# A change to a kernel

A Trainium2 kernel in raw Bass. Each change is traced through the code before it is run; then its result is given, and at the end why.

## The inputs

From the reference program:

~~~python
kernel_name = 'mk_early_fusion_d2_tok_img256_r4_ecc6dc'
~~~

The reference program's inputs, by name, type and shape:

~~~text
x: float32 [8, 1, 1024, 64]
txt: float32 [8, 32, 64]
L0_tok_d_gamma_batched: float32 [1024, 1024]
L0_tok_Wq: float32 [64, 64]
L0_tok_bq: float32 [64]
L0_tok_Wk: float32 [64, 64]
L0_tok_bk: float32 [64]
L0_tok_Wv: float32 [64, 64]
L0_tok_bv: float32 [64]
L0_tok_Wo: float32 [64, 64]
L0_tok_bo: float32 [64]
L0_tok_prelu_a: float32 []
L0_attn_qkv_w: float32 [64, 192]
L0_attn_qkv_b: float32 [192]
L0_attn_proj_w: float32 [64, 64]
L0_attn_proj_b: float32 [64]
L0_attn_rpb_table: float32 [127, 8]
L0_ffn_gate_w: float32 [64, 16]
L0_ffn_gate_b: float32 [16]
L0_ffn_w1: float32 [16, 64, 128]
L0_ffn_b1: float32 [16, 128]
L0_ffn_w2: float32 [16, 128, 64]
L0_ffn_b2: float32 [16, 64]
L0_ffn_gamma: float32 [64]
L0_ffn_beta: float32 [64]
L1_attn_Wq: float32 [64, 64]
L1_attn_Wkv: float32 [128, 64]
L1_attn_Wproj: float32 [64, 64]
L1_attn_bproj: float32 [64]
L1_ffn_ln1_w: float32 [64]
L1_ffn_ln2_w: float32 [64]
L1_ffn_wq: float32 [64, 64]
L1_ffn_wk: float32 [32, 64]
L1_ffn_wv: float32 [32, 64]
L1_ffn_wo: float32 [64, 64]
L1_ffn_router_w: float32 [8, 64]
L1_ffn_w1: float32 [8, 170, 64]
L1_ffn_w2: float32 [8, 64, 170]
L1_ffn_w3: float32 [8, 170, 64]
~~~

## The kernel

This version passes the check below. Parts that the changes do not touch are left out, as marked.

~~~python
from contextlib import ExitStack
import numpy as np
import concourse.bass as bass
from concourse import mybir
F32 = mybir.dt.float32
BF16 = mybir.dt.bfloat16
U32 = mybir.dt.uint32
ALU = mybir.AluOpType
ACT = mybir.ActivationFunctionType
AX = mybir.AxisListType
P = 128
B = 8
TX = 1024
TT = 32
N = TX + TT
C = 64
# ... lines 17 to 19 left out
BANK = 512
# ... lines 21 to 23 left out
ENGINES = ("sp", "pool", "pe", "act", "dve")
class Names:
    def __init__(self, nc, ctx, const, stage):
        self.nc, self.ctx, self.const, self.stage = nc, ctx, const, stage
        self.side = ("left", "right")[const["building"] % 2]
    def sb(self, name, shape, dt=F32):
        return self.ctx.enter_context(self.nc.sbuf_tensor(f"{self.stage}_{name}", shape, dt, side=self.side))
    def sems(self, *names):
        held, made = self.const["held"][self.const["building"]]
        new = [held.enter_context(self.nc.semaphore(f"{self.stage}_{n}")) for n in names]
        made.extend(new)
        return new
    def pool_dma(self, const, n):
        return [const["ctx"].enter_context(self.nc.semaphore(f"{self.stage}_pool_dma{i}")) for i in range(n)]
def enter(eng, const, who):
    no, done = const["no"], const["done"]
# ... lines 40 to 92 left out
    parts = const["early"].get((no + 1, who), {})
# ... lines 94 to 116 left out
def at_least(eng, sem, value):
    if not isinstance(value, int) or value > 0:
        eng.wait_ge(sem, value)
# ... lines 120 to 131 left out
def arrived(eng, sems, b, par, n=1):
# ... lines 133 to 137 left out
    place = {"activate": 1, "y_turn": 2, "x_turn": 1, "q": 3, "k": 5, "v": 6}
    ACC, SIDE = (4, 5), 6
    with ExitStack() as ctx:
        nm = Names(nc, ctx, const, "mix")
# ... lines 142 to 159 left out
        S = dict(zip(names, nm.sems(*names)))
# ... lines 161 to 184 left out
            def load(b, par):
                sp.dma_start(x[:, par, :, :], a["x"][bass.ds(b, 1), 0].rearrange("b (t p) c -> p (b t) c", p=P))\
                    .then_inc(x_in[par], 16)
# ... lines 188 to 333 left out
            def end_rows(b, par):
                act.wait_ge(S["yt_mm"], b + 1)
                at_least(act, S["stored"], b * 16)
                act.activation(res[:, :, :].rearrange("p t c -> p (t c)"), ps[:, SIDE + 1, :], ACT.Identity)\
                    .then_inc(S["res_made"], 1)
# ... lines 339 to 415 left out
def heads_prep(nc, a, const, ps, h_in, qt_d, kt_d, v_d, vt_d):
    H, D = 8, 8
    R = 64
    with ExitStack() as ctx:
        nm = Names(nc, ctx, const, "pre")
        h = nm.sb("h", [P, 2, NT, C])
        bst = nm.sb("bst", [P, NT, 6])
        stats = nm.sb("stats", [P, NT, 2])
# ... lines 424 to 432 left out
        rest = nm.sb("rest", [P, 5, 2, 2 * C])
# ... lines 434 to 453 left out
        def parts(x, m, slot0, n, step=1):
# ... lines 455 to 463 left out
        def load(sp, b, par):
            arrived_rows(sp, b)
            src = h_b[bass.ds(b, 1), :, :]
            sp.dma_start(h[:, par, 0:FULL, :], src[:, 0:TX, :].rearrange("b (t p) c -> p (b t) c", p=P)).then_inc(h_in_s[par], 16)
            for r in (0, TT):
                sp.dma_start(h[r:r + TT, par, FULL, :], src[:, TX:N, :].rearrange("b n c -> (b n) c")).then_inc(h_in_s[par], 16)
# ... lines 470 to 481 left out
        def norm(dve, b, par):
            dve.wait_ge(rstd_made, b + 1)
            at_least(dve, xt_mm, b * 3)
            dve.tensor_tensor(cen[:, :, :], h[:, par, :, :], stats[:, :, 0:1].broadcast_to([P, NT, C]), ALU.subtract)\
                .then_inc(cen_made, 1)
            dve.wait_ge(cen_made, b + 1)
            dve.tensor_tensor(xn[:, :, :], cen[:, :, :], rstd[:, :].unsqueeze(2).broadcast_to([P, NT, C]), ALU.mult)\
                .then_inc(xn_made, 1)
# ... lines 490 to 753 left out
def attend_causal(nc, a, const, ps, qt_d, kt_d, v_d, vt_d, o_d):
    stage = "cau"
# ... lines 756 to 760 left out
    D = 16
    DV = D + 1
    RING, MRING, QT = 4, 3, 3
# ... lines 764 to 779 left out
    NM = len(maxes)
    AHEAD, BETWEEN = 9, 3
# ... lines 782 to 786 left out
        nm = Names(nc, ctx, const, stage)
# ... lines 788 to 803 left out
        stored = nm.pool_dma(const, 2)
# ... lines 805 to 821 left out
        def load(sp, it, u):
            bi, pp = pair_of(it, u)
            if pp == 0:
                arrived_heads(sp, (it * U + u) // PPB)
            for dst, src in ((qT[:, u, :, :], qt_d[bi, pp].rearrange("b w p n -> p (b w) n")),
                             (kT[:, u, :], kt_d[bi, pp].rearrange("b p n -> (b p) n")),
                             (v[:, u, :, :, :], v_d[bi, pp].rearrange("b p (t s d) -> (b p) t s d", t=NT, s=2)),
                             (vt[:, u, :, :], vt_d[bi].rearrange("b p (h d) -> (b p) h d", d=32)[:, 2 * pp:2 * pp + 2, :])):
                sp.dma_start(dst, src).then_inc(loads[u], 16)
# ... lines 831 to 1063 left out
def attend_heads(nc, a, const, ps, qt_d, kt_d, v_d, vt_d, o_d, corner):
    stage = "att"
# ... lines 1066 to 1068 left out
    D = 8
    DV = D + 1
    QT, MRING, PRING = 2, 3, 4
# ... lines 1072 to 1079 left out
    NM = len(maxes)
    AHEAD, BETWEEN = 9, 3
# ... lines 1082 to 1084 left out
    place = [(m - AHEAD if m >= AHEAD else side.index(("max", 2, m))) % MRING for m in range(NM)]
    cut = [len(side) * c // NU for c in range(NU + 1)]
    with ExitStack() as ctx:
        nm = Names(nc, ctx, const, stage)
# ... lines 1089 to 1108 left out
        stored = nm.pool_dma(const, 2)
# ... lines 1110 to 1400 left out
def project(nc, a, const, ps, stage, heads, D, o_d, w_in_d, bias_d, res_d, h_out, least=None):
    NO = o_d.shape[1]
    DV = D + 1
    HR = heads * DV
    OB, RB = 3, 4
    with ExitStack() as ctx:
        nm = Names(nc, ctx, const, stage)
# ... lines 1408 to 1417 left out
        S = dict(zip(("w_in", "b_made", "sum_made", "ot_mm", "den_made", "rden_made", "att_made", "xt_mm", "xt_cp", "y_mm",
                      "hn_made"),
                     nm.sems("w_in", "b_made", "sum_made", "ot_mm", "den_made", "rden_made", "att_made", "xt_mm", "xt_cp",
                             "y_mm", "hn_made")))
        o_in = nm.sems("o_in0", "o_in1", "o_in2")
        res_in = nm.sems("res_in0", "res_in1", "res_in2", "res_in3")
        stored = nm.sems("stored0", "stored1")
        block = const["block"]
        FRONT, XT, Y = (0, 6), 2, 4
        PAIRS = FULL // 2
# ... lines 1428 to 1430 left out
        parts = ((0, C), (C, HR))
        arrived_heads = const["ready_of"][const["building"] - 1]
        def load(eng, b):
            arrived_heads(eng, b)
            at_least(eng, S["sum_made" if NO == 2 else "ot_mm"], b - OB + 1)
            for r0, r1 in parts:
                eng.dma_start(o[r0:r1, b % OB, :, :], o_d[bass.ds(b, 1), :, r0:r1, :].rearrange("b e r n -> r (b e) n"))\
                    .then_inc(o_in[b % OB], 16)
# ... lines 1439 to 1446 left out
        def rows_in(eng, b):
# ... lines 1448 to 1508 left out
        def _(pe):
            enter(pe, const, "pe")
            def front(b, par):
# ... lines 1512 to 1516 left out
                for t in range(NT):
                    src = osum[:, par, t * P:t * P + rows(t)] if NO == 2 else o[:, b % OB, 0, t * P:t * P + rows(t)]
# ... lines 1519 to 1612 left out
MT = 6
MN = MT * P
MK = B * N // MN
EN = MN // 2
def relu_units(nc, a, const, ps, stage, h_in, h_out, gate_w, gate_b, w1_d, b1_d, w2_d, b2_d, wg_d):
    E = 16
    PAIRS = E // 2
    N_PAIRS = MK * PAIRS
    SLOTS, SIDE, ACC = 3, 6, 7
    XN, XT, RING, AHEAD = 4, 3, 6, 4
    place = {"stats": -14, "aggregate": -13, "root": -13, "norm": -12, "t0": -11, "t0_cp": -11, "logits": -10, "top": -10,
             "gap": -9, "exp": -9, "pick": -8, "share": -8, "w_turn": -7, "w_turn_cp": -6, "w_out": -6,
             "sums": 7, "y_turn": 10, "add": 10, "moments": 11, "end_root": 11, "end": 12, "scale": 12}
    FIRST, LAST = -14, N_PAIRS + 5
    uses = sorted([(j * PAIRS + place[n], n, j) for n in ("t0", "logits", "w_turn", "y_turn") for j in range(MK)],
                  key=lambda x: x[0])
    use_no = {(n, j): i for i, (_, n, j) in enumerate(uses)}
    with ExitStack() as ctx:
        nm = Names(nc, ctx, const, stage)
# ... lines 1632 to 1635 left out
        w2 = nm.sb("w2", [P, E, C])
# ... lines 1637 to 1642 left out
        stats = nm.sb("stats", [P, MT, 2])
# ... lines 1644 to 1648 left out
        x1 = nm.sb("x1", [P, XT, EN])
# ... lines 1650 to 1653 left out
        gap = nm.sb("gap", [P, MT, E])
# ... lines 1655 to 1657 left out
        top = nm.sb("top", [P, MT, E])
        tot = nm.sb("tot", [P, 2, MT])
        wt = nm.sb("wt", [P, MT, E])
        wT = nm.sb("wT", [P, 2, EN])
        gate = nm.sb("gate", [P, RING, 2, EN])
        gx = nm.sb("gx", [P, 2, 2, EN])
# ... lines 1664 to 1679 left out
        S = dict(zip(names, nm.sems(*names)))
        h_sem = nm.sems("h_in0", "h_in1")
        gate_sem = nm.sems(*(f"gate_in{i}" for i in range(RING)))
        block = const["block"]
        def halves(s):
            return slice(s * C, (s + 1) * C)
        def at(step, offset):
            j, rest = divmod(step - offset, PAIRS)
            return j if rest == 0 and 0 <= j < MK else None
# ... lines 1689 to 1702 left out
        def load(sp, j, par):
            arrived_rows(sp, ((j + 1) * MN - 1) // N)
            for s in range(2):
                sp.dma_start(tiles_of(h[:, par, :, :], s), rows_of(h_in, j, s)).then_inc(h_sem[par], 16)
# ... lines 1707 to 1723 left out
        def norm(dve, j):
            dve.wait_ge(S["rstd_made"], j + 1)
            dve.wait_ge(S["cen_made"], j + 1)
            if j >= 2:
                dve.wait_ge(S["side_mm"], use_no["t0", j - 2] + 1)
            dve.tensor_tensor(xm[:, j % 2, :, 1:C], cen[:, :, 1:C], rstd[:, :].unsqueeze(2).broadcast_to([P, MT, C - 1]), ALU.mult)\
                .then_inc(S["xm_made"], 1)
# ... lines 1731 to 1748 left out
        def _(sp):
# ... lines 1750 to 1760 left out
            def end_rows(k):
                at_least(sp, S["res_made"], k)
                for s in range(2):
                    sp.dma_start(tiles_of(hb[:, :, :], s), rows_of(h_in, k, s)).then_inc(S["e_in"], 16)
# ... lines 1765 to 1767 left out
                    sp.dma_start(rows_of(h_out, k, s), tiles_of(res[:, :, :], s)).then_inc(S["stored"], 16)
            def gates_out(j):
                sp.wait_ge(S["side_read"], use_no["w_turn", j] + 1)
                at_least(sp, S["gx_made"], (j - 1) * PAIRS)
                sp.dma_start(wg_d[j % 2], wT[0:2 * E, j % 2, :]).then_inc(S["w_out"], 16)
            def gates_in(m):
                j, q = divmod(m, PAIRS)
                sp.wait_ge(S["w_out"], 16 * (j + 1))
                at_least(sp, S["gx_made"], m - RING + 1)
                for s in range(2):
                    src = wg_d[j % 2, s * E + 2 * q:s * E + 2 * q + 2, :].rearrange("e n -> (e n)")
                    sp.dma_start(gate[halves(s), m % RING, :, :].rearrange("p e n -> p (e n)"),
                                 src.rearrange("(o x) -> o x", o=1).broadcast_to([C, 2 * EN])).then_inc(gate_sem[m % RING], 16)
# ... lines 1781 to 1856 left out
        def _(pe):
            enter(pe, const, "pe")
            def side_free(name, j):
                at_least(pe, S["side_read"], use_no[name, j])
# ... lines 1861 to 1867 left out
            def logits(j):
# ... lines 1869 to 1873 left out
            def w_turn(j):
# ... lines 1875 to 1880 left out
            def y_turn(j):
# ... lines 1882 to 1925 left out
        def _(act):
# ... lines 1927 to 1932 left out
            def exp(j):
# ... lines 1934 to 1944 left out
            def sums(j):
# ... lines 1946 to 1962 left out
        def _(dve):
            enter(dve, const, "dve")
            not_early(dve, const, "dve")
            def top_(j):
                dve.wait_ge(S["side_mm"], use_no["logits", j] + 1)
                dve.tensor_copy(lg[:, :, :], ps[:, SIDE, 0:MT * E].rearrange("p (t e) -> p t e", e=E)).then_inc(S["side_read"], 1)
# ... lines 1969 to 1972 left out
            def gap_(j):
# ... lines 1974 to 1979 left out
            SHARES = 7
            def doer(j, count):
                c = [count]
                def done(op):
                    op.then_inc(S["share_made"], 1)
                    c[0] += 1
                    dve.wait_ge(S["share_made"], j * SHARES + c[0])
                return done
            def pick(j):
                dve.wait_ge(S["share_made"], j * SHARES + 1)
                done = doer(j, 1)
# ... lines 1991 to 1998 left out
            def share(j):
                done = doer(j, 5)
# ... lines 2001 to 2006 left out
            def gated(m):
                j = m // PAIRS
                dve.wait_ge(gate_sem[m % RING], 32 * (m // RING + 1))
                if m % PAIRS == 0:
                    dve.wait_ge(S["side_read"], use_no["t0", j] + 1)
                at_least(dve, S["z_mm"], 2 * (m - 2) + 2)
                dve.tensor_tensor(gx[:, m % 2, :, :], x1[:, j % XT, :].unsqueeze(1).broadcast_to([P, 2, EN]),
                                  gate[:, m % RING, :, :], ALU.mult).then_inc(S["gx_made"], 1)
            def add(j):
                dve.wait_ge(S["side_mm"], use_no["y_turn", j] + 1)
                dve.wait_ge(S["xn_made"], j + 1)
                dve.tensor_tensor(y1[:, :, :], ps[:, SIDE, 0:EN].rearrange("p (t c) -> p t c", c=C), xn[:, j % XN, :, :], ALU.add)\
                    .then_inc(S["side_read"], 1)
                dve.wait_ge(S["side_read"], use_no["y_turn", j] + 1)
# ... lines 2021 to 2023 left out
            def moments(j):
# ... lines 2025 to 2029 left out
                dve.tensor_scalar(var2[:, :], stats2[:, :, 1], LN_EPS, None, ALU.add).then_inc(S["var2_made"], 1)
# ... lines 2031 to 2043 left out
            dve.wait_ge(S["iota_set"], 1)
            for step in range(FIRST, LAST):
                if 0 <= step + 2 < N_PAIRS:
                    gated(step + 2)
                side_parts(step, parts)
                if step == N_PAIRS - 2 * PAIRS:
                    early(dve, const, "dve", 0)
                if step == N_PAIRS - PAIRS + 3:
                    early(dve, const, "dve", 1)
# ... lines 2053 to 2060 stand in the diff
    MK = -(-B * N // (2 * EN))
    N_UNITS = MK * UN
    def en(j):
# ... lines 2064 to 2085 stand in the diff
        h = nm.sb("h", [P, 2, MT, C])
        sqr = nm.sb("sqr", [P, MT, C])
        ssum = nm.sb("ssum", [P, MT])
        var = nm.sb("var", [P, MT])
# ... lines 2090 to 2092 left out
        x1 = nm.sb("x1", [P, 2, EN])
# ... lines 2094 to 2097 left out
        gap = nm.sb("gap", [P, MT, E])
        ex = nm.sb("ex", [P, MT, E])
        eq = nm.sb("eq", [P, 2, MT, E])
        mask = nm.sb("mask", [P, MT, E])
        top = nm.sb("top", [P, MT, E])
# ... lines 2103 to 2125 stand in the diff
        def tiles_of(t, j, s):
            return t[:, 0:mt(j), :].rearrange("p (t s) c -> p s t c", s=2)[:, s, :, :]
        def halves(s):
            return slice(s * C, (s + 1) * C)
        def at(step, offset):
            j, rest = divmod(step - offset, UN)
            return j if rest == 0 and 0 <= j < MK else None
# ... lines 2133 to 2140 left out
        def column(n):
            q, i = divmod(n % UN, 3)
            return ((2 * q + i) if i < 2 else E + q) * P
        NROWS = 16
        arrived_rows = const["ready_of"][const["building"] - 1]
        def load(sp, j, par):
            arrived_rows(sp, (j * 2 * EN + 2 * en(j) - 1) // N)
            for s in range(2):
                sp.dma_start(tiles_of(h[:, par, :, :], j, s), rows_of(h_in, j, s)).then_inc(h_sem[par], 16)
        def stats(dve, j):
            dve.wait_ge(S["sqr_made"], j + 1)
            at_least(dve, S["rstd_made"], j)
            dve.tensor_reduce(ssum[:, 0:mt(j)], sqr[:, 0:mt(j), :], AX.X, ALU.add).then_inc(S["sum_made"], 1)
            dve.wait_ge(S["sum_made"], j + 1)
            dve.tensor_scalar(var[:, 0:mt(j)], ssum[:, 0:mt(j)], 1.0 / C, RMS_EPS, ALU.mult, ALU.add).then_inc(S["var_made"], 1)
        def fetch(sp):
            load(sp, 0, 0)
            sp.dma_start(nw[:, :], norm_w.rearrange("(o c) -> o c", o=1).broadcast_to([P, C])).then_inc(S["vec_in"], 16)
            load(sp, 1, 1)
            for r in (0, C):
                sp.dma_start(w13[r:r + C, 0, :], w1_d).then_inc(S["w_in"], 16)
                sp.dma_start(w13[r:r + C, 1, :], w3_d).then_inc(S["w_in"], 16)
        const["early"][const["building"], "dve"] = {2: lambda dve: stats(dve, 0)}
        yield fetch
        @block.sync
# ... lines 2166 to 2175 stand in the diff
                for s in range(2):
                    sp.dma_start(tiles_of(hb[:, :, :], j, s), rows_of(outer, j, s)).then_inc(S["e_in"], 16)
                    sp.dma_start(tiles_of(xb[:, :, :], j, s), rows_of(h_in, j, s)).then_inc(S["e_in"], 16)
            def store(j):
# ... lines 2180 to 2191 stand in the diff
        @block.gpsimd
# ... lines 2193 to 2199 stand in the diff
            tidy(pool, const)
            pool.wait_ge(S["half_set"], 1)
            def norm(j):
# ... lines 2203 to 2205 left out
                pool.tensor_tensor(sqr[:, 0:mt(j), :], h[:, par, 0:mt(j), :], h[:, par, 0:mt(j), :], ALU.mult).then_inc(S["sqr_made"], 1)
                pool.wait_ge(S["var_made"], j + 1)
                pool.tensor_tensor(rstd[:, 0:mt(j)], var[:, 0:mt(j)], half[:, 0:mt(j)], ALU.pow).then_inc(S["rstd_made"], 1)
# ... lines 2209 to 2212 left out
                if j >= 2:
                    pool.wait_ge(S["side_mm"], use_no["t0", j - 2] + 1)
                pool.tensor_tensor(xn[:, par, 0:mt(j), :], cen[:, 0:mt(j), :], nw[:, :].unsqueeze(1).broadcast_to([P, mt(j), C]),
                                   ALU.mult).then_inc(S["xn_made"], 1)
                pool.wait_ge(S["xn_made"], j + 1)
            def rests(j):
                pool.wait_ge(S["e_in"], (j + 1) * 64)
                if j > 0:
                    pool.wait_ge(S["side_read"], use_no["y_turn", j - 1] + 1)
                pool.tensor_tensor(hx[:, 0:mt(j), :], hb[:, 0:mt(j), :], xb[:, 0:mt(j), :], ALU.add).then_inc(S["hx_made"], 1)
# ... lines 2223 to 2232 stand in the diff
                rests(j)
        @block.tensor
        def _(pe):
            enter(pe, const, "pe")
            def side_free(name, j):
                at_least(pe, S["side_read"], use_no[name, j])
            def t0(j):
                pe.wait_ge(S["xn_made"], j + 1)
                side_free("t0", j)
                for t in range(mt(j) // 2):
                    mm = pe.transpose(ps[:, SIDE, t * P:(t + 1) * P],
                                      xn[:, j % 2, 2 * t:2 * t + 2, :].rearrange("p s c -> p (s c)"), const["eye"][:, :])
                mm.then_inc(S["side_mm"], 1)
            def logits(j):
                side_free("logits", j)
                for t in range(mt(j) // 2):
                    mm = pe.matmul(ps[:, SIDE, t * 2 * E:(t + 1) * 2 * E], x1[:, j % 2, t * P:(t + 1) * P],
# ... lines 2250 to 2260 stand in the diff
                side_free("y_turn", j)
# ... lines 2262 to 2309 stand in the diff
                    third(step + 1)
                if 0 <= step + 3 < N_UNITS:
                    first(step + 3)
# ... lines 2313 to 2353 stand in the diff
            enter(dve, const, "dve")
            not_early(dve, const, "dve")
            def made(j, name):
                dve.wait_ge(S[name], j + 1)
            def top_(j):
                dve.wait_ge(S["side_mm"], use_no["logits", j] + 1)
                dve.tensor_copy(lg[:, 0:mt(j), :], ps[:, SIDE, 0:mt(j) * E].rearrange("p (t e) -> p t e", e=E))\
                    .then_inc(S["side_read"], 1)
                dve.wait_ge(S["side_read"], use_no["logits", j] + 1)
                for t in range(mt(j)):
                    st = dve.max(m8[:, t, :], lg[:, t, :])
                st.then_inc(S["max_made"], 1)
            def gap_(j):
                made(j, "max_made")
                dve.tensor_tensor(gap[:, 0:mt(j), :], lg[:, 0:mt(j), :], m8[:, 0:mt(j), 0:1].broadcast_to([P, mt(j), E]), ALU.subtract)\
                    .then_inc(S["gap_made"], 1)
# ... lines 2370 to 2376 stand in the diff
                    op.then_inc(S["share_made"], 1)
                    c[0] += 1
                    dve.wait_ge(S["share_made"], j * SHARES + c[0])
                return done
            def pick(j):
                dve.wait_ge(S["share_made"], j * SHARES + 1)
                done = doer(j, 1)
# ... lines 2384 to 2389 left out
            def probs(j):
                done = doer(j, 4)
                made(j, "exp_made")
                done(dve.tensor_reduce(tot[:, 0, 0:mt(j)], ex[:, 0:mt(j), :], AX.X, ALU.add))
                done(dve.reciprocal(tot[:, 1, 0:mt(j)], tot[:, 0, 0:mt(j)]))
                done(dve.tensor_tensor(prob[:, 0:mt(j), :], ex[:, 0:mt(j), :], tot[:, 1, 0:mt(j)].unsqueeze(2).broadcast_to([P, mt(j), E]), ALU.mult))
                done(dve.tensor_tensor(top[:, 0:mt(j), :], mask[:, 0:mt(j), :], prob[:, 0:mt(j), :], ALU.mult))
            def share(j):
                done = doer(j, 8)
# ... lines 2399 to 2444 stand in the diff
    H, D = 8, 8
    DV = D + 1
    with ExitStack() as ctx:
        nm = Names(nc, ctx, const, "lin")
        h = nm.sb("h", [P, 2, NT, C])
        bst = nm.sb("bst", [P, NT, 6])
        stats = nm.sb("stats", [P, NT, 2])
# ... lines 2452 to 2471 left out
        S = dict(zip(names, nm.sems(*names)))
        S.update(zip(("stored",), nm.pool_dma(const, 1)))
        h_sem = nm.sems("h_in0", "h_in1")
# ... lines 2475 to 2481 left out
        def load(sp, b, par):
            arrived_rows(sp, b)
            bi = bass.ds(b, 1)
            sp.dma_start(h[:, par, 0:FULL, :], h_b[bi, 0:TX, :].rearrange("b (t p) c -> p (b t) c", p=P)).then_inc(h_sem[par], 16)
            sp.dma_start(h[0:TT, par, FULL, :], h_b[bi, TX:N, :].rearrange("b n c -> (b n) c")).then_inc(h_sem[par], 16)
# ... lines 2487 to 2500 left out
        def norm(dve, b, par):
            made(dve, b, "rstd_made")
            at_least(dve, S["xt_mm"], b * 3)
            for t in range(NT):
                dve.tensor_scalar(xn[:, t, :], h[:, par, t, :], stats[:, t, 0:1], rstd[:, t:t + 1], ALU.subtract,
                                  ALU.mult).then_inc(S["xn_made"], 1)
# ... lines 2507 to 2655 left out
def causal_prep(nc, a, const, ps, h_in, u_d, qt_d, kt_d, v_d, vt_d):
    HQ, HK, D = 4, 2, 16
    HR = HQ + HK
    with ExitStack() as ctx:
        nm = Names(nc, ctx, const, "cpr")
        h = nm.sb("h", [P, 2, NT, C])
        bst = nm.sb("bst", [P, NT, 6])
        stats = nm.sb("stats", [P, NT, 2])
# ... lines 2664 to 2693 left out
        S = dict(zip(names, nm.sems(*names)))
# ... lines 2695 to 2701 left out
        XT, QKV, TURN = 0, 2, 5
# ... lines 2703 to 2710 left out
        def slots(x, slot0, n, step=1):
# ... lines 2712 to 2719 left out
        def load(sp, b, par):
            arrived_rows(sp, b)
            bi = bass.ds(b, 1)
            sp.dma_start(h[:, par, 0:FULL, :], h_b[bi, 0:TX, :].rearrange("b (t p) c -> p (b t) c", p=P)).then_inc(h_sem[par], 16)
            for r in (0, TT):
                sp.dma_start(h[r:r + TT, par, FULL, :], h_b[bi, TX:N, :].rearrange("b n c -> (b n) c")).then_inc(h_sem[par], 16)
# ... lines 2726 to 2817 left out
        def _(pe):
# ... lines 2819 to 2843 left out
            def stacks_turn(b):
                pe.wait_ge(S["low_made"], b * 2 + 2)
                for c, (kind, i, _) in enumerate(TURNS):
# ... lines 2847 to 2850 left out
                    if kind is not None:
                        src = qs if kind == "q" else ks
                        for t in range(FULL):
                            mm = pe.transpose(bank[:, t * P:(t + 1) * P], src[:, t, i, :], const["eye16"][:, :])
                    else:
                        for x in range(HR):
                            src, y = (qs, x) if x < HQ else (ks, x - HQ)
# ... lines 2858 to 3048 left out
def _spread(parts, experts_, hidden):
    tiles = -(-hidden // P)
    out = np.zeros((parts, experts_, tiles * P), np.float32)
    for e in range(experts_):
        w = hidden // experts_
        out[:, e, e * w:(e + 1) * w] = 1.0
    return out.reshape(parts * experts_, tiles * P)
def _units(w):
    experts_, rows_, width = w.shape
    whole = w[:, :, :P].transpose(1, 0, 2).reshape(rows_, experts_ * P)
    rest = np.zeros((rows_, experts_, C), np.float32)
    rest[:, :, :width - P] = w[:, :, P:].transpose(1, 0, 2)
    return np.concatenate([whole, rest.reshape(rows_, experts_ * C)], axis=1)
def layout(x):
# ... lines 3063 to 3082 left out
    out["L1_ffn_w1u"] = _units(x["L1_ffn_w1"].transpose(0, 2, 1))
    out["L1_ffn_w3u"] = _units(x["L1_ffn_w3"].transpose(0, 2, 1))
    out["L1_ffn_w2u"] = _units(x["L1_ffn_w2"]).T
    out["L1_attn_WqT"] = x["L1_attn_Wq"].T
    out["L1_attn_WkvT"] = x["L1_attn_Wkv"].T
    out["L1_attn_WprojT"] = x["L1_attn_Wproj"].T
    out["L1_ffn_wqkvT"] = np.concatenate([x["L1_ffn_wq"], x["L1_ffn_wk"], x["L1_ffn_wv"]]).T
# ... lines 3090 to 3096 stand in the diff
    out["block_of"] = block_of.reshape(C, 8, 9)
    return {k: np.ascontiguousarray(v) for k, v in out.items()}
def program(nc, a, out):
    with ExitStack() as ctx:
        ps = ctx.enter_context(nc.psum_tensor("ps", [P, 8, BANK], F32))
        const = {
            "eye": ctx.enter_context(nc.sbuf_tensor("eye", [P, P], F32)),
            "eye16": ctx.enter_context(nc.sbuf_tensor("eye16", [P, P], BF16)),
            "ctx": ctx,
            "passed": ctx.enter_context(nc.semaphore("passed")),
            "tidied": ctx.enter_context(nc.semaphore("tidied")),
            "zeroed": ctx.enter_context(nc.semaphore("cst_zeroed")),
            "made": ctx.enter_context(nc.semaphore("cst_made")),
            "done": {x: ctx.enter_context(nc.semaphore(f"done_{x}")) for x in ENGINES},
            "held": {}, "fetch": {}, "ready_of": {}, "early": {}, "psum_left": {}, "building": 0, "no": 0,
        }
        def dram(name, shape, dt=F32):
            return nc.dram_tensor(name, shape, dt, kind="Internal").ap()
        hid = [dram(f"hidden_{i}", [B * N, C]) for i in range(5)]
        qt_d = dram("qt_d", [B, 4, P, N], BF16)
        kt_d = dram("kt_d", [B, 4, P, N], BF16)
        v_d = dram("v_d", [B, P, 4 * NT * 2 * 9])
        vt_d = dram("vt_d", [B, 64, 8 * 9])
# ... lines 3120 to 3125 stand in the diff
        cv_d = dram("cv_d", [B, 2, P, NT * 64])
        cvt_d = dram("cvt_d", [B, 64, 4 * 32])
        co_d = dram("co_d", [B, 2, 4 * 17, N])
        stages = (
# ... lines 3130 to 3133 left out
            relu_units(nc, a, const, ps, "mo0", hid[1], hid[2], a["L0_ffn_gate_w"], a["L0_ffn_gate_b"], a["L0_ffn_w1s"],
                       a["L0_ffn_b1f"], a["L0_ffn_w2s"], a["L0_ffn_b2"], wg_d),
            linear_attn(nc, a, const, ps, hid[2], l_d),
            project(nc, a, const, ps, "lpr", 8, 8, l_d, a["L1_attn_WprojT"], a["L1_attn_bproj"], hid[2], hid[3], least=1e-6),
            causal_prep(nc, a, const, ps, hid[3], u_d, cqt_d, ckt_d, cv_d, cvt_d),
# ... lines 3139 to 3145 stand in the diff
            const["held"][no] = (ExitStack(), [])
            const["fetch"][no] = next(stages[no])
            if const["fetch"][no] is None:
                del const["fetch"][no]
# ... lines 3150 to 3177 left out
~~~

## The check

Each version is built for the chip and then run in the instruction-level simulator with its race detector on. The run must end, and the outputs must be finite and agree with the reference within bounds. A version can fail by a data race, a semaphore race, a deadlock, NaN or inf, wrong values, a read of memory that it has not written, or a refusal by the build. The simulator fills memory that was never written with NaN and refuses most reads of bytes that still belong to an earlier tile.

## Change 1, to the kernel above

~~~diff
--- before.py
+++ after.py
@@ -2053,8 +2053,8 @@
                 if step == N_PAIRS - PAIRS + 5:
                     early(dve, const, "dve", 2)
         yield ready
-def expert_units(nc, a, const, ps, stage, h_in, outer, h_out, gate_w, norm_w, w1_d, w3_d, w2_d, sel_d):
-    E, EP, E3 = 8, 4, 24
+def expert_units(nc, a, const, ps, stage, h_in, outer, h_out, gate_w, norm_w, w1_d, w3_d, w2_d, wg_d):
+    E, EP = 8, 4
     UN = 3 * EP
     HID = UN * P
     MT, EN = 8, BANK
@@ -2064,22 +2064,20 @@
         return min(EN, (B * N - j * 2 * EN) // 2)
     def mt(j):
         return 2 * en(j) // P
-    Z1, Z3, SIDE, ACC = (0, 2), 4, 6, 7
-    ACT_RING, G_RING, GX = 3, 2, 4
-    place = {"t0": -13, "t0_cp": -10, "logits": -10, "top": -9, "gap": -8, "exp": -6, "pick": -7, "prob": -6, "share": -5,
-             "parts": -4, "w_turn": -4, "w_turn_cp": -1, "stats": -15, "sums": 14, "y_turn": 17, "add": 18}
-    gate_step = [3 * (e // 2) - 3 + e % 2 for e in range(E)]
-    FIRST, LAST = -16, N_UNITS + 7
-    uses = sorted([(j * UN + place[n], n, j) for n in ("t0", "logits", "w_turn", "y_turn") for j in range(MK)]
-                  + [(j * UN + gate_step[e], e, j) for e in range(E) for j in range(MK)], key=lambda x: x[0])
+    Z1_RING, Z3, SIDE, ACC = 3, 4, 6, (3, 7)
+    ACT_RING, G_RING, GATES = 3, 2, 4
+    QUADS = ((0, 0), (1, 1), (0, 1), (1, 0))
+    place = {"t0": -17, "t0_cp": -14, "logits": -14, "top": -13, "gap": -12, "exp": -10, "pick": -11, "prob": -10, "share": -9,
+             "w_turn": -8, "w_turn_cp": -5, "w_out": -5, "stats": -19, "sums": 14, "whole": 12, "y_turn": 17, "add": 18}
+    FIRST, LAST = -20, N_UNITS + 7
+    uses = sorted([(j * UN + place[n], n, j) for n in ("t0", "logits", "w_turn", "y_turn") for j in range(MK)],
+                  key=lambda x: x[0])
     use_no = {(n, j): i for i, (_, n, j) in enumerate(uses)}
     with ExitStack() as ctx:
         nm = Names(nc, ctx, const, stage)
         w13 = nm.sb("w13", [P, 2, HID])
         gw = nm.sb("gw", [P, 2, E])
         w2 = nm.sb("w2", [P, UN, C])
-        sel = nm.sb("sel", [P, E * C], BF16)
-        sone = nm.sb("sone", [P, E * C])
         iota = nm.sb("iota", [P, E])
         nw = nm.sb("nw", [P, C])
         half = nm.sb("half", [P, MT])
@@ -2103,23 +2101,24 @@
         prob = nm.sb("prob", [P, MT, E])
         tot = nm.sb("tot", [P, 5, MT])
         wt = nm.sb("wt", [P, MT, E])
-        wrest = nm.sb("wrest", [P, MT, E])
-        stk = nm.sb("stk", [P, MT, C], BF16)
-        wT = nm.sb("wT", [P, 2, EN], BF16)
-        gx = nm.sb("gx", [P, GX, EN])
+        wT = nm.sb("wT", [2 * E, 2, EN])
+        gate = nm.sb("gate", [P, GATES, 2, EN])
+        gx = nm.sb("gx", [P, 2, 2, EN])
         act1 = nm.sb("act1", [P, ACT_RING, 2, EN])
         g = nm.sb("g", [P, G_RING, 2, EN])
+        y0 = nm.sb("y0", [P, EN])
         y = nm.sb("y", [P, EN])
         hb = nm.sb("hb", [P, MT, C])
         xb = nm.sb("xb", [P, MT, C])
         hx = nm.sb("hx", [P, MT, C])
         res = nm.sb("res", [P, MT, C])
-        names = ("blank", "w_in", "gate_in", "vec_in", "rows_in", "e_in", "iota_set", "half_set", "sel_made",
+        names = ("blank", "w_in", "gate_in", "vec_in", "rows_in", "e_in", "iota_set", "half_set",
                  "sqr_made", "sum_made", "var_made", "rstd_made", "cen_made", "xn_made", "side_mm", "side_read",
-                 "lg_made", "max_made", "gap_made", "exp_made", "share_made", "stk_made", "z1_mm", "z3_mm",
-                 "act_made", "g_made", "acc_mm", "y_cp", "hx_made", "stored")
+                 "lg_made", "max_made", "gap_made", "exp_made", "share_made", "wt_made", "w_out", "gx_made", "z1_mm", "z3_mm",
+                 "act_made", "g_made", "acc_mm", "y0_cp", "y_cp", "hx_made", "stored")
         S = dict(zip(names, nm.sems(*names)))
         h_sem = nm.sems("h_in0", "h_in1")
+        gate_sem = nm.sems(*(f"gates_in{i}" for i in range(GATES)))
         block = const["block"]
         def rows_of(d, j, s):
             return d[bass.ds(j * 2 * EN + s * en(j), en(j)), :].rearrange("(t p) c -> p t c", p=P)
@@ -2166,10 +2165,9 @@
         def _(sp):
             enter(sp, const, "sp")
             first_loads(sp, const)
-            sp.wait_ge(S["blank"], 2)
+            sp.wait_ge(S["blank"], 1)
             for s in range(2):
                 sp.dma_start(gw[halves(s), s, :], gate_w).then_inc(S["gate_in"], 16)
-                sp.dma_start(sone[s * C:s * C + E3, :], sel_d).then_inc(S["gate_in"], 16)
             sp.dma_start(w2[:, :, :], w2_d.rearrange("(i p) c -> p i c", p=P)).then_inc(S["rows_in"], 16)
             def end_rows(j):
                 at_least(sp, S["hx_made"], j)
@@ -2180,12 +2178,33 @@
                 sp.wait_ge(S["side_read"], use_no["y_turn", j] + 1)
                 for s in range(2):
                     sp.dma_start(rows_of(h_out, j, s), tiles_of(res[:, :, :], j, s)).then_inc(S["stored"], 16)
-            for j in range(MK):
-                end_rows(j)
-                if j + 2 < MK:
-                    sp.wait_ge(S["xn_made"], j + 1)
-                    load(sp, j + 2, j % 2)
-                if j > 0:
+            def gates_out(j):
+                sp.wait_ge(S["side_read"], use_no["w_turn", j] + 1)
+                at_least(sp, S["gx_made"], (j - 1) * EP)
+                sp.dma_start(wg_d[j % 2, 0:2 * E, 0:en(j)], wT[:, j % 2, 0:en(j)]).then_inc(S["w_out"], 16)
+            def gates_in(m):
+                j, q = divmod(m, EP)
+                sp.wait_ge(S["w_out"], 16 * (j + 1))
+                at_least(sp, S["gx_made"], m - GATES + 1)
+                for s in range(2):
+                    src = wg_d[j % 2, s * E + 2 * q:s * E + 2 * q + 2, 0:en(j)]
+                    sp.dma_start(gate[halves(s), m % GATES, :, 0:en(j)],
+                                 src.rearrange("(o e) n -> o e n", o=1).broadcast_to([C, 2, en(j)])).then_inc(gate_sem[m % GATES], 16)
+            end_rows(0)
+            for step in range(FIRST, LAST):
+                j = at(step, place["w_out"])
+                if j is not None:
+                    gates_out(j)
+                m, rest = divmod(step + 5, 3)
+                if rest == 0 and 0 <= m < MK * EP:
+                    gates_in(m)
+                j = at(step, -18 - UN)
+                if j is not None and j >= 2:
+                    sp.wait_ge(S["xn_made"], j - 1)
+                    load(sp, j, j % 2)
+                j = at(step, 7)
+                if j is not None and j > 0:
+                    end_rows(j)
                     store(j - 1)
             store(MK - 1)
             sp.wait_ge(S["stored"], 32 * MK)
@@ -2193,7 +2212,6 @@
         def _(pool):
             enter(pool, const, "pool")
             pool.memset(gw[:, :, :], 0.0).then_inc(S["blank"], 1)
-            pool.memset(stk[:, :, :], 0.0).then_inc(S["blank"], 1)
             pool.memset(half[:, :], -0.5).then_inc(S["half_set"], 1)
             pool.iota(iota[:, :], pattern=[[1, E]], base=0, channel_multiplier=0,
                       allow_small_or_imprecise_dtypes=True).then_inc(S["iota_set"], 1)
@@ -2223,10 +2241,6 @@
                 pool.wait_ge(S["hx_made"], j + 1)
             pool.wait_ge(S["vec_in"], 16)
             norm(0)
-            pool.wait_ge(S["gate_in"], 16 * 4)
-            for s in range(2):
-                pool.tensor_copy(sel[s * C:s * C + E3, :], sone[s * C:s * C + E3, :]).then_inc(S["sel_made"], 1)
-                pool.wait_ge(S["sel_made"], s + 1)
             for j in range(MK):
                 if j + 1 < MK:
                     norm(j + 1)
@@ -2250,11 +2264,11 @@
                                    gw[:, :, :].rearrange("p s e -> p (s e)"), start=True, stop=True)
                 mm.then_inc(S["side_mm"], 1)
             def w_turn(j):
-                pe.wait_ge(S["stk_made"], j * 3 + 3)
+                pe.wait_ge(S["wt_made"], j + 1)
                 side_free("w_turn", j)
                 for t in range(mt(j) // 2):
-                    mm = pe.transpose(ps[:, SIDE, :].bitcast(BF16)[:, t * P:(t + 1) * P],
-                                      stk[:, 2 * t:2 * t + 2, :].rearrange("p s e -> p (s e)"), const["eye16"][:, :])
+                    mm = pe.transpose(ps[0:2 * E, SIDE, t * P:(t + 1) * P],
+                                      wt[:, 2 * t:2 * t + 2, :].rearrange("p s e -> p (s e)"), const["eye"][:, :])
                 mm.then_inc(S["side_mm"], 1)
             def y_turn(j):
                 pe.wait_ge(S["y_cp"], j + 1)
@@ -2262,48 +2276,42 @@
                 for t in range(mt(j) // 2):
                     mm = pe.transpose(ps[:, SIDE, t * P:(t + 1) * P], y[:, t * P:(t + 1) * P], const["eye"][:, :])
                 mm.then_inc(S["side_mm"], 1)
-            def gates(j, e):
-                side_free(e, j)
-                for s in range(2):
-                    mm = pe.matmul(ps[halves(s), SIDE, 0:en(j)], sel[s * C:s * C + E3, e * C:(e + 1) * C],
-                                   wT[s * C:s * C + E3, j % 2, 0:en(j)], start=True, stop=True)
-                mm.then_inc(S["side_mm"], 1)
             def first(n):
                 j = n // UN
                 if n % UN == 0:
                     pe.wait_ge(S["side_read"], use_no["t0", j] + 1)
-                at_least(pe, S["act_made"], n - 1)
                 for s in range(2):
-                    mm = pe.matmul(ps[:, Z1[n % 2] + s, 0:en(j)], w13[halves(s), 0, column(n):column(n) + P],
-                                   x1[halves(s), j % 2, 0:en(j)], start=True, stop=True)
-                mm.then_inc(S["z1_mm"], 1)
+                    at_least(pe, S["act_made"], 2 * n + s - Z1_RING + 1)
+                    for c in range(2):
+                        mm = pe.matmul(ps[halves(c), (2 * n + s) % Z1_RING, 0:en(j)],
+                                       w13[halves(s), 0, column(n) + c * C:column(n) + (c + 1) * C],
+                                       x1[halves(s), j % 2, 0:en(j)], start=True, stop=True)
+                    mm.then_inc(S["z1_mm"], 1)
             def third(n):
                 j, experts = n // UN, experts_of(n)
                 at_least(pe, S["g_made"], n)
-                pe.wait_ge(S["side_read"], use_no[experts[-1], j] + 1)
-                m = P // len(experts)
-                for i, e in enumerate(experts):
-                    for s in range(2):
-                        mm = pe.matmul(ps[i * m:(i + 1) * m, Z3 + s, 0:en(j)],
-                                       w13[halves(s), 1, column(n) + i * m:column(n) + (i + 1) * m],
-                                       gx[halves(s), e % GX, 0:en(j)], start=True, stop=True)
+                m = j * EP + experts[0] // 2
+                pe.wait_ge(S["gx_made"], m + 1)
+                for s, c in QUADS:
+                    e = experts[c % len(experts)]
+                    mm = pe.matmul(ps[halves(c), Z3 + s, 0:en(j)], w13[halves(s), 1, column(n) + c * C:column(n) + (c + 1) * C],
+                                   gx[halves(s), m % 2, e % 2, 0:en(j)], start=True, stop=True)
                 mm.then_inc(S["z3_mm"], 1)
             def second(n):
                 j, i = divmod(n, UN)
                 pe.wait_ge(S["g_made"], n + 1)
                 if i == 0:
                     at_least(pe, S["y_cp"], j)
-                for s in range(2):
-                    mm = pe.matmul(ps[halves(s), ACC, 0:en(j)], w2[:, column(n) // P, :], g[:, n % G_RING, s, 0:en(j)],
-                                   start=i == 0, stop=i == UN - 1)
+                for r, s in QUADS:
+                    mm = pe.matmul(ps[halves(s), ACC[r], 0:en(j)], w2[halves(r), column(n) // P, :],
+                                   g[halves(r), n % G_RING, s, 0:en(j)], start=i == 0, stop=i == UN - 1)
                 mm.then_inc(S["acc_mm"], 1)
             parts = (("t0", t0), ("logits", logits), ("w_turn", w_turn), ("y_turn", y_turn))
             for step in range(FIRST, LAST):
-                if step == -13:
-                    pe.wait_ge(S["gate_in"], 16 * 4)
+                if step == place["logits"]:
+                    pe.wait_ge(S["gate_in"], 16 * 2)
                 if step == -3:
                     pe.wait_ge(S["w_in"], 16 * 4)
-                    pe.wait_ge(S["sel_made"], 2)
                 if step == 0:
                     pe.wait_ge(S["rows_in"], NROWS)
                 if 0 <= step + 1 < N_UNITS:
@@ -2313,41 +2321,37 @@
                 if 0 <= step < N_UNITS:
                     second(step)
                 side_parts(step, parts)
-                for e in range(E):
-                    j = at(step, gate_step[e])
-                    if j is not None:
-                        gates(j, e)
         @block.scalar
         def _(act):
             enter(act, const, "act")
             def turned(j):
                 act.wait_ge(S["side_mm"], use_no["t0", j] + 1)
                 if j >= 2:
-                    act.wait_ge(S["z1_mm"], (j - 1) * UN)
-                    act.wait_ge(S["side_read"], use_no[E - 1, j - 2] + 1)
+                    act.wait_ge(S["z1_mm"], 2 * (j - 1) * UN)
+                    act.wait_ge(S["gx_made"], (j - 1) * EP)
                 act.activation(x1[:, j % 2, 0:en(j)], ps[:, SIDE, 0:en(j)], ACT.Identity).then_inc(S["side_read"], 1)
             def exp(j):
                 act.wait_ge(S["gap_made"], j + 1)
-                if j > 0:
-                    act.wait_ge(S["stk_made"], j * 3)
+                at_least(act, S["wt_made"], j)
                 act.activation(ex[:, 0:mt(j), :], gap[:, 0:mt(j), :], ACT.Exp).then_inc(S["exp_made"], 1)
             def w_turned(j):
                 act.wait_ge(S["side_mm"], use_no["w_turn", j] + 1)
-                act.activation(wT[:, j % 2, 0:en(j)], ps[:, SIDE, :].bitcast(BF16)[:, 0:en(j)], ACT.Identity)\
+                at_least(act, S["w_out"], 16 * (j - 1))
+                act.activation(wT[:, j % 2, 0:en(j)], ps[0:2 * E, SIDE, 0:en(j)], ACT.Identity)\
                     .then_inc(S["side_read"], 1)
             def sums(j):
                 act.wait_ge(S["acc_mm"], (j + 1) * UN)
-                if j > 0:
-                    act.wait_ge(S["side_mm"], use_no["y_turn", j - 1] + 1)
-                act.activation(y[:, 0:en(j)], ps[:, ACC, 0:en(j)], ACT.Identity).then_inc(S["y_cp"], 1)
+                at_least(act, S["y_cp"], j)
+                act.activation(y0[:, 0:en(j)], ps[:, ACC[0], 0:en(j)], ACT.Identity).then_inc(S["y0_cp"], 1)
             parts = (("t0_cp", turned), ("exp", exp), ("w_turn_cp", w_turned), ("sums", sums))
             for n in range(FIRST, LAST):
                 if 0 <= n < N_UNITS:
-                    act.wait_ge(S["z1_mm"], n + 1)
                     at_least(act, S["g_made"], n - ACT_RING + 1)
                     w = en(n // UN)
-                    act.activation(act1[:, n % ACT_RING, :, 0:w], ps[:, Z1[n % 2]:Z1[n % 2] + 2, 0:w], ACT.Silu)\
-                        .then_inc(S["act_made"], 1)
+                    for s in range(2):
+                        act.wait_ge(S["z1_mm"], 2 * n + s + 1)
+                        act.activation(act1[:, n % ACT_RING, s, 0:w], ps[:, (2 * n + s) % Z1_RING, 0:w], ACT.Silu)\
+                            .then_inc(S["act_made"], 1)
                 side_parts(n, parts)
         @block.vector
         def _(dve):
@@ -2370,7 +2374,7 @@
                 for t in range(mt(j)):
                     st = dve.max_index(i8[:, t, :], m8[:, t, :], lg[:, t, :])
                 st.then_inc(S["share_made"], 1)
-            SHARES = 13
+            SHARES = 11
             def doer(j, count):
                 c = [count]
                 def done(op):
@@ -2399,46 +2403,44 @@
                 done(dve.tensor_reduce(tot[:, 2, 0:mt(j)], top[:, 0:mt(j), :], AX.X, ALU.add))
                 done(dve.tensor_scalar(tot[:, 3, 0:mt(j)], tot[:, 2, 0:mt(j)], 1e-9, None, ALU.add))
                 done(dve.reciprocal(tot[:, 4, 0:mt(j)], tot[:, 3, 0:mt(j)]))
-                done(dve.tensor_tensor(wt[:, 0:mt(j), :], top[:, 0:mt(j), :], tot[:, 4, 0:mt(j)].unsqueeze(2).broadcast_to([P, mt(j), E]), ALU.mult))
-            def parts_(j):
-                done = doer(j, 12)
                 if j > 0:
                     dve.wait_ge(S["side_mm"], use_no["w_turn", j - 1] + 1)
-                dve.tensor_copy(stk[:, 0:mt(j), 0:E], wt[:, 0:mt(j), :]).then_inc(S["stk_made"], 1)
-                dve.wait_ge(S["stk_made"], j * 3 + 1)
-                done(dve.tensor_tensor(wrest[:, 0:mt(j), :], wt[:, 0:mt(j), :], stk[:, 0:mt(j), 0:E], ALU.subtract))
-                dve.tensor_copy(stk[:, 0:mt(j), E:2 * E], wrest[:, 0:mt(j), :]).then_inc(S["stk_made"], 1)
-                dve.wait_ge(S["stk_made"], j * 3 + 2)
-                dve.tensor_tensor(stk[:, 0:mt(j), 2 * E:E3], wrest[:, 0:mt(j), :], stk[:, 0:mt(j), E:2 * E], ALU.subtract)\
-                    .then_inc(S["stk_made"], 1)
-            def gated(j, e):
-                dve.wait_ge(S["side_mm"], use_no[e, j] + 1)
-                last = j * UN + 3 * (e // 2 - GX // 2) + 2
-                at_least(dve, S["z3_mm"], last + 1)
-                dve.tensor_tensor(gx[:, e % GX, 0:en(j)], x1[:, j % 2, 0:en(j)], ps[:, SIDE, 0:en(j)], ALU.mult).then_inc(S["side_read"], 1)
+                dve.tensor_tensor(wt[:, 0:mt(j), :], top[:, 0:mt(j), :], tot[:, 4, 0:mt(j)].unsqueeze(2).broadcast_to([P, mt(j), E]), ALU.mult)\
+                    .then_inc(S["wt_made"], 1)
+            def gated(m):
+                j, q = divmod(m, EP)
+                dve.wait_ge(gate_sem[m % GATES], 32 * (m // GATES + 1))
+                if q == 0:
+                    dve.wait_ge(S["side_read"], use_no["t0", j] + 1)
+                at_least(dve, S["z3_mm"], 3 * (m - 2) + 3)
+                dve.tensor_tensor(gx[:, m % 2, :, 0:en(j)], x1[:, j % 2, 0:en(j)].unsqueeze(1).broadcast_to([P, 2, en(j)]),
+                                  gate[:, m % GATES, :, 0:en(j)], ALU.mult).then_inc(S["gx_made"], 1)
+            def whole(j):
+                dve.wait_ge(S["y0_cp"], j + 1)
+                if j > 0:
+                    dve.wait_ge(S["side_mm"], use_no["y_turn", j - 1] + 1)
+                dve.tensor_tensor(y[:, 0:en(j)], ps[:, ACC[1], 0:en(j)], y0[:, 0:en(j)], ALU.add).then_inc(S["y_cp"], 1)
             def add(j):
                 dve.wait_ge(S["side_mm"], use_no["y_turn", j] + 1)
                 made(j, "hx_made")
                 at_least(dve, S["stored"], j * 32)
                 dve.tensor_tensor(res[:, 0:mt(j), :], ps[:, SIDE, 0:en(j)].rearrange("p (t c) -> p t c", c=C), hx[:, 0:mt(j), :], ALU.add)\
                     .then_inc(S["side_read"], 1)
-            parts = (("top", top_), ("gap", gap_), ("pick", pick), ("prob", probs), ("share", share), ("parts", parts_),
-                     ("stats", lambda j: stats(dve, j) if j > 0 else None), ("add", add))
+            parts = (("top", top_), ("gap", gap_), ("pick", pick), ("prob", probs), ("share", share),
+                     ("stats", lambda j: stats(dve, j) if j > 0 else None), ("whole", whole), ("add", add))
             for n in range(FIRST, LAST):
-                if n == -13:
+                if n == place["top"]:
                     dve.wait_ge(S["iota_set"], 1)
-                    dve.wait_ge(S["blank"], 2)
                 if 0 <= n < N_UNITS:
-                    dve.wait_ge(S["act_made"], n + 1)
+                    dve.wait_ge(S["act_made"], 2 * n + 2)
                     dve.wait_ge(S["z3_mm"], n + 1)
                     at_least(dve, S["acc_mm"], n - G_RING + 1)
                     w = en(n // UN)
                     dve.tensor_tensor(g[:, n % G_RING, :, 0:w], act1[:, n % ACT_RING, :, 0:w], ps[:, Z3:Z3 + 2, 0:w], ALU.mult)\
                         .then_inc(S["g_made"], 1)
-                for e in range(E):
-                    j = at(n, gate_step[e] + 1)
-                    if j is not None:
-                        gated(j, e)
+                m, rest = divmod(n + 2, 3)
+                if rest == 0 and 0 <= m < MK * EP:
+                    gated(m)
                 side_parts(n, parts)
         yield None
 def linear_attn(nc, a, const, ps, h_in, o_d):
@@ -3090,7 +3092,6 @@
     out["L1_ffn_woT"] = x["L1_ffn_wo"].T
     out["L1_ffn_router_wT"] = x["L1_ffn_router_w"].T
     out["rope_cos"], out["rope_sin"] = _rope(N, 16)
-    out["spread64"] = _spread(3, 8, 8 * C)
     block_of = np.zeros((8, 8, 8, 9), np.float32)
     for h in range(8):
         block_of[h, :, h, :] = 1.0
@@ -3120,6 +3121,7 @@
         o_d = dram("o_d", [B, 2, 8 * 9, N])
         l_d = dram("l_d", [B, 1, 8 * 9, N])
         u_d = dram("u_d", [B * N, C])
+        wg1_d = dram("wg1_d", [2, 2 * 8, BANK])
         wg_d = dram("wg_d", [2, 2 * 16, 3 * P])
         cqt_d = dram("cqt_d", [B, 2, 2, P, N], BF16)
         ckt_d = dram("ckt_d", [B, 2, P, N], BF16)
@@ -3139,7 +3141,7 @@
             attend_causal(nc, a, const, ps, cqt_d, ckt_d, cv_d, cvt_d, co_d),
             project(nc, a, const, ps, "cpj", 4, 16, co_d, a["L1_ffn_woT"], None, u_d, hid[4]),
             expert_units(nc, a, const, ps, "mo1", hid[4], hid[3], out, a["L1_ffn_router_wT"], a["L1_ffn_ln2_w"],
-                         a["L1_ffn_w1u"], a["L1_ffn_w3u"], a["L1_ffn_w2u"], a["spread64"]),
+                         a["L1_ffn_w1u"], a["L1_ffn_w3u"], a["L1_ffn_w2u"], wg1_d),
         )
         def build(no):
             const["building"] = no
~~~

### Trace

1. Hunks in order.
- Signature: `sel_d` becomes `wg_d`; `E3` goes.
- Constants: z1 ring of banks 0-2, Z3 banks 4-5, SIDE 6, ACC banks 3 and 7. `place` moves: `stats` -15 to -19, `t0` -13 to -17, `w_turn` -4 to -8; `w_out` and `whole` are new; `add` stays 18. The gate uses leave `uses`.
- Buffers: `sel`, `sone`, `wrest`, `stk` go; `gate`, `y0` are new; `wT` and `gx` are reshaped.
- Semaphores: `sel_made`, `stk_made` go; `wt_made`, `w_out`, `gx_made`, `y0_cp`, `gates_in0..3` are new.
- SP: a stepped loop with `gates_out`, `gates_in`, loads, `end_rows`, `store`.
- Pool: the stk memset and sel copies go; the norm/rests loop stays.
- PE: `w_turn` in fp32, `gates` gone, `first`/`third`/`second` in quadrants.
- ACT: one Silu per half; `sums` writes `y0`. DVE: `gated` per pair, `whole`, SHARES 11.
- Host and DRAM: `spread64` goes, `wg1_d` [2,16,512] comes.

2. Sizes. B*N = 8448 and 2*EN = 1024 give MK = 9; en = 512 for j = 0..7 and 128 for j = 8. UN = 12, N_UNITS = 108. `wT` [16,2,512] is copied to `wg_d[j % 2, 0:16, 0:en]`, which fits `wg1_d`.

3. PSUM in `first`. Does bank (2n+s)%3 get overwritten early? For k = 2n+s the previous use is k-3, which needs act_made k-2; the line waits `2 * n + s - Z1_RING + 1` = k-2. For k = 0..2 there is no wait, and k = 3 waits 1. Each bank is written by one row half s only, with two column halves c. The Trainium skill's PSUM page warns of different row tiles in one bank; here the two row halves use different banks. Closed.

4. PSUM in `third` and `second`. In `third` the row half is s and the bank is Z3+s. In `second` the row half is r and the bank is ACC[r], each (r, s) pair opening its own half of partitions with `start=i == 0`. `y0` takes bank 3 and `whole` adds bank 7, one PSUM input and one SBUF input. `second` at i = 0 waits `y_cp >= j`, so both banks are drained. Closed.

5. The gate path through DRAM. `gates_out(j)` runs at 12j-5 and `gates_in(4j)` at the same step after it, waiting `w_out` 16(j+1): the read is ordered behind the write. Rewriting `wg_d[j % 2]` waits gx_made (j-1)*4, so every pair of j-2 was loaded and used. `gates_in(m)` waits gx_made m-3, so `gated(m-4)` has left slot m%4. `gated(m)` waits 32*(m//4+1), two DMAs of 16 on a semaphore of its slot. `wT` slot reuse waits w_out 16(j-1), which is `gates_out(j-2)`. Row s*8+2q matches the transpose of `wt[:, 2t:2t+2, :]`. Closed.

6. `gx` slots. `gated(m)` waits z3_mm 3(m-2)+3 = 3m-3, the last unit of pair m-2 being 3m-4. `third` waits gx_made m+1. `gated(m)` is issued at DVE step 3m-2, before PE step 3m-1 needs it. Closed.

7. Does `whole` at DVE step 12j+12 wait on ACT step 12j+14 in a cycle? ACT there needs `first(12j+14)`, issued at PE step 12j+11, and g_made 12j+12, already met by g(12j+11). At the same ACT step `exp(j+2)` (12(j+2)-10) comes first and needs `gap_` at DVE step 12j+12; in the DVE `parts` gap precedes whole. Closed.

8. SIDE uses. Positions modulo 12 are t0 7, logits 10, w_turn 4, y_turn 5. `y_turn(0)` at PE step 17 waits for the read of `w_turn(2)` (step 16) by ACT at step 19. ACT 19 needs z1 of unit 19, issued at PE step 16, and g_made 17. DVE reaches g(16) without this. Closed by those counts.

9. `stats` moved from -15 to -19 while `add` stayed at 18. Does the DVE order still agree with Pool's? `stats(dve, j)` begins `dve.wait_ge(S["sqr_made"], j + 1)`; Pool makes it in `norm(j)`. The Pool order is norm(0), then per j: `norm(j + 1)`, `rests(j)`. So it runs norm(0), norm(1), rests(0), norm(2), rests(1), norm(3).
- stats(1): step -7, needs norm(1), which precedes any rests. Passes.
- stats(2): step 5, needs norm(2), behind rests(0). That has no `side_read` wait since j = 0; its `e_in` 64 comes from `end_rows(0)` before the SP loop. Passes.
- stats(3): step 36-19 = 17, needs norm(3), behind rests(1).

10. rests(1) waits `S["side_read"], use_no["y_turn", 0] + 1`. The increment of that use is in `add(0)`, at DVE step 0+18 = 18. DVE at step 17 is in stats(3), waiting for sqr_made 4, and has not reached step 18. Pool cannot leave rests(1) to issue the multiply of norm(3).

11. Could another increment meet that side_read value? Uses are served in order: each PE user waits `side_free` for all earlier reads, and the next use after y_turn(0) is t0(3) at step 19, whose `side_free` needs the same read. So `add(0)` alone brings the count there. Could sqr_made reach 4 otherwise? Only the Pool line increments it among the printed ones, once per norm.

12. Did the older placing escape this? With -15, stats(3) was at step 21, behind add(0) at step 18. With -19 the general pair is stats(j+2) at 12j+5 against add(j-1) at 12j+6, one step too early, for every j from 1. The body of `side_parts` is left out, but each call gives a step and a parts list, and `at(step, offset)` is printed; a step's parts come before the next step's, so 17 comes before 18.

13. The rest, briefly. `load(3)` at SP step 6 waits xn_made 2, met by norm(1). `end_rows(1)` at SP step 19 also stands before rests(1), but the DVE-Pool cycle does not depend on it. After the cycle closes, PE stops at t0(3), which needs xn_made 4.

14. Weighing. Bank layout, gate ring and DRAM ordering all close. One fault remains, certain on every schedule: DVE step 17 waits for Pool's norm(3), Pool's rests(1) waits for `add(0)`, and `add(0)` is behind step 17 on the DVE queue, which the Trainium skill calls strict FIFO. No data fault was found ahead of it. The forecast is a hang in this last stage.

Verdict before the run: it deadlocks (chance of passing: 3 in 100).

### Result

The version deadlocked.

~~~text
DeadlockException: Deadlock detected!
simulate(): machine quiescent with 6 timeline(s) still parked — deadlock:
  Core 0: DVE waits for PL, PL waits for ACT, ACT waits for DVE.
  Core 0: DVE is stuck at I-40110 (EventSemaphore, just before kernel.py:2152): mo1_sqr_made (Sem224) is 3 and must be >= 4. PL I-37058 (TensorTensor, kernel.py:2224) would add 1, but comes 2 instructions after I-37054, where PL is stuck; 5 more instructions would add to it.
  Core 0: PL is stuck at I-37054 (TensorTensor, kernel.py:2240): mo1_side_read (Sem164) is 9 and must be >= 10. ACT I-39354 (Activation, kernel.py:2332) would add 1, but comes 7 instructions after I-39342, where ACT is stuck; 26 more instructions would add to it.
  Core 0: ACT is stuck at I-39342 (EventSemaphore, just before kernel.py:2353): mo1_g_made (Sem113) is 18 and must be >= 19. DVE I-40117 (TensorTensor, kernel.py:2439) would add 1, but comes 4 instructions after I-40110, where DVE is stuck; 89 more instructions would add to it.
  Core 0: PE is stuck at I-37549 (EventSemaphore, just before kernel.py:2297): mo1_g_made (Sem113) is 18 and must be >= 19. DVE I-40117 (TensorTensor, kernel.py:2439) would add 1, but comes 4 instructions after I-40110, where DVE is stuck; 89 more instructions would add to it.
  Core 0: SP is stuck at I-36790 (DMACopy, kernel.py:2180): mo1_side_read (Sem164) is 9 and must be >= 10. ACT I-39354 (Activation, kernel.py:2332) would add 1, but comes 7 instructions after I-39342, where ACT is stuck; 26 more instructions would add to it.
~~~

## Trying a fix

Steps 9 to 12 found it: DVE's `mo1_sqr_made` 3 of 4 is stats(3), PL's `mo1_side_read` 9 of 10 is rests(1), and the missing read is add(0). The -19 for `stats` set it off. Since add(j-3) runs at 12j-18, -17 puts stats(j) behind it.

~~~diff
--- before.py
+++ after.py
@@ -2069,5 +2069,5 @@
     QUADS = ((0, 0), (1, 1), (0, 1), (1, 0))
     place = {"t0": -17, "t0_cp": -14, "logits": -14, "top": -13, "gap": -12, "exp": -10, "pick": -11, "prob": -10, "share": -9,
-             "w_turn": -8, "w_turn_cp": -5, "w_out": -5, "stats": -19, "sums": 14, "whole": 12, "y_turn": 17, "add": 18}
+             "w_turn": -8, "w_turn_cp": -5, "w_out": -5, "stats": -17, "sums": 14, "whole": 12, "y_turn": 17, "add": 18}
     FIRST, LAST = -20, N_UNITS + 7
     uses = sorted([(j * UN + place[n], n, j) for n in ("t0", "logits", "w_turn", "y_turn") for j in range(MK)],
~~~

stats(3) now stands at DVE step 19, behind add(0) at 18, so rests(1) can leave and norm(3) follow. t0(3) at PE step 19 waits for it, but g(19) is issued before stats(3), and `end_rows(1)` at SP step 19 needs only ACT step 19, which needs g_made 17. No new cycle appears. The risk is a fault in the later, never simulated units or in left-out waits. Chance of passing: 88 in 100.

The patched version passed the check.

The run confirms that `stats(j)` behind `add(j-3)` ends the deadlock in the simulator; the patched version was not run on a chip. The patch cures the fault and gives up two of the four steps of extra lead for `stats`. The forecast's "needs only ACT step 19" is too narrow: the SP path to `end_rows(1)` also waits `gx_made` 5 and `hx_made` 1. A -18 with `add` listed first likely serves too, untested.

## Why change 1 failed

The rule comes from the code: a queue must not wait on something that only its own later instruction can bring about. Before the change the place -15 put each `stats(j)` three steps behind `add(j-3)`, which protected the same Pool order. A chip would hang too (not run): the waits are in the program, and the PSUM page of the Trainium skill calls the VectorE and GpSimdE queues strict FIFO.

The trace in hindsight. The verdict before the run was right. Steps 9 and 10 decided it, with step 11 tying the awaited `side_read` count to `add(0)`. The message for PL names ACT I-39354 instead, which is the read in `turned(3)`; that read waits for `t0(3)` on PE, and the `side_free` of `t0(3)` itself waits for `side_read` 10, so only `add(0)` can bring the count there.

Step 13 is false in "PE stops at t0(3), which needs xn_made 4": PE stops earlier, at step 18, in `third(19)`, where `at_least(pe, S["g_made"], n)` needs 19 and the value is 18.

Step 3 is false in "Each bank is written by one row half s only": in the ring of three, bank 0 takes k = 0 with s = 0 and k = 3 with s = 1. The `act_made` wait before k = 3 keeps the two uses apart, so the closing stands.

Step 12 rests partly on the left-out body of `side_parts`, which it says; the DVE stop at `sqr_made` bears it out. The deadlock does not test the closings of steps 3 to 8 for the later, never simulated units; the patched version, which moves only `stats`, supports them in the simulator.

To carry over. When a stage offset in a software pipeline is moved earlier, recompute for a middle trip which other engine's queue order its wait depends on, and check that nothing ahead of the awaited instruction there needs a step the waiting queue has yet to reach.
